# Layer-0 bias add, zeroing of G and clearing of the aggregate buffer redistributed over the engines

A Trainium2 kernel in raw Bass, reviewed for correctness before it was run.

## The reference

~~~python
import numpy as np
import jax
import jax.numpy as jnp
def _softmax(x, axis=-1):
    return jax.nn.softmax(x, axis=axis)
def _gelu(x):
    return jax.nn.gelu(x, approximate=True)
def _silu(x):
    return jax.nn.silu(x)
def _sigmoid(x):
    return jax.nn.sigmoid(x)
def _layernorm(x, axis=-1, eps=1e-05):
    m = jnp.mean(x, axis=axis, keepdims=True)
    v = jnp.var(x, axis=axis, keepdims=True)
    return (x - m) / jnp.sqrt(v + eps)
def _scatter_add(tgt, idx, src, axis=0):
    return tgt.at[idx].add(src)
def _segment_sum(src, seg, n):
    return jax.ops.segment_sum(src, seg, n)
kernel_name = 'mk_gnn_preln_d2_gnn_r8_348419'
def setup_inputs(seed: int=0):
    np.random.seed(seed)
    _w = jnp.asarray
    def _rec_inputs():
        import jax
        import jax.numpy as jnp
        _gk = jax.random.key(seed)
        x = -6.415e-05 + 1 * jax.random.normal(jax.random.fold_in(_gk, 1), (1250, 512), jnp.float32)
        _s = jax.random.randint(jax.random.fold_in(_gk, 2), (10000,), 0, 1250, jnp.int32)
        _d = jax.random.randint(jax.random.fold_in(_gk, 3), (10000,), 0, 1250, jnp.int32)
        _loop = jnp.arange(1250, dtype=jnp.int32)
        src = jnp.concatenate([_s, _d, _loop])
        dst = jnp.concatenate([_d, _s, _loop])
        _o = jnp.argsort(dst, stable=True)
        src = src[_o]
        dst = dst[_o]
        edge_attr_64 = 0.000279952 + 1.00013 * jax.random.normal(jax.random.fold_in(_gk, 12), (21250, 64), jnp.float32)
        edge_type_32 = jax.random.randint(jax.random.fold_in(_gk, 14), (21250,), 0, 32, jnp.int32)
        edge_weight1 = jax.random.uniform(jax.random.fold_in(_gk, 15), (21250, 1), jnp.float32, 0.0, 0.999996)
        return (x, src, dst, edge_attr_64, edge_type_32, edge_weight1)
    x, src, dst, edge_attr_64, edge_type_32, edge_weight1 = _rec_inputs()
    def _L0_gnn_setup():
        import jax, jax.numpy as jnp
        import numpy as np
        N_NODES = 2500
        N_EDGES = 40000
        IN_FEAT = 512
        OUT_FEAT = 512
        NUM_RELS = 32
        NUM_BASES = 8
        key = jax.random.key(seed)
        ks = jax.random.split(key, 8)
        x = jax.random.normal(ks[0], (N_NODES, IN_FEAT), dtype=jnp.float32)
        bases = jax.random.normal(ks[1], (NUM_BASES, IN_FEAT, OUT_FEAT), dtype=jnp.float32) * (1.0 / np.sqrt(IN_FEAT))
        w_comp = jax.random.normal(ks[2], (NUM_RELS, NUM_BASES), dtype=jnp.float32) * (1.0 / np.sqrt(NUM_BASES))
        h_bias = jnp.zeros((OUT_FEAT,), dtype=jnp.float32)
        norm = jax.random.uniform(ks[3], (N_EDGES, 1), dtype=jnp.float32)
        src = jax.random.randint(ks[4], (N_EDGES,), 0, N_NODES, dtype=jnp.int32)
        dst = jax.random.randint(ks[5], (N_EDGES,), 0, N_NODES, dtype=jnp.int32)
        etype = jnp.sort(jax.random.randint(ks[6], (N_EDGES,), 0, NUM_RELS, dtype=jnp.int32))
        return {'x': x, 'bases': bases, 'w_comp': w_comp, 'h_bias': h_bias, 'norm': norm, 'src': src, 'dst': dst, 'etype': etype}
    _L0_gnn_all = _L0_gnn_setup()
    _L0_gnn_in = {k: v for k, v in _L0_gnn_all.items() if k in ('bases', 'w_comp', 'h_bias')}
    del _L0_gnn_all
    def _L1_gnn_setup():
        import jax, jax.numpy as jnp
        import numpy as np
        N_NODES = 2500
        N_EDGES = 40000
        HIDDEN = 512
        EDGE_DIM = 64
        LN_EPS = 1e-05
        def mish(x):
            return x * jnp.tanh(jax.nn.softplus(x))
        key = jax.random.key(seed)
        ks = jax.random.split(key, 8)
        s = lambda fan_in: 1.0 / np.sqrt(fan_in)
        return {'x': jax.random.normal(ks[0], (N_NODES, HIDDEN), dtype=jnp.float32), 'edge_index': jax.random.randint(ks[1], (2, N_EDGES), 0, N_NODES, dtype=jnp.int64), 'edge_attr': jax.random.normal(ks[2], (N_EDGES, EDGE_DIM), dtype=jnp.float32), 'W1': jax.random.normal(ks[3], (2 * HIDDEN + EDGE_DIM, HIDDEN), dtype=jnp.float32) * s(2 * HIDDEN + EDGE_DIM), 'b1': jnp.zeros((HIDDEN,), dtype=jnp.float32), 'W2': jax.random.normal(ks[4], (HIDDEN, HIDDEN), dtype=jnp.float32) * s(HIDDEN), 'b2': jnp.zeros((HIDDEN,), dtype=jnp.float32), 'W3': jax.random.normal(ks[5], (2 * HIDDEN, HIDDEN), dtype=jnp.float32) * s(2 * HIDDEN), 'b3': jnp.zeros((HIDDEN,), dtype=jnp.float32), 'W4': jax.random.normal(ks[6], (HIDDEN, HIDDEN), dtype=jnp.float32) * s(HIDDEN), 'b4': jnp.zeros((HIDDEN,), dtype=jnp.float32), 'gamma': jnp.ones((HIDDEN,), dtype=jnp.float32), 'beta': jnp.zeros((HIDDEN,), dtype=jnp.float32)}
    _L1_gnn_all = _L1_gnn_setup()
    _L1_gnn_in = {k: v for k, v in _L1_gnn_all.items() if k in ('W1', 'b1', 'W2', 'b2', 'W3', 'b3', 'W4', 'b4', 'gamma', 'beta')}
    del _L1_gnn_all
    return {'x': x, 'src': src, 'dst': dst, 'edge_attr_64': edge_attr_64, 'edge_type_32': edge_type_32, 'edge_weight1': edge_weight1, 'L0_gnn_bases': _L0_gnn_in['bases'], 'L0_gnn_w_comp': _L0_gnn_in['w_comp'], 'L0_gnn_h_bias': _L0_gnn_in['h_bias'], 'L1_gnn_W1': _L1_gnn_in['W1'], 'L1_gnn_b1': _L1_gnn_in['b1'], 'L1_gnn_W2': _L1_gnn_in['W2'], 'L1_gnn_b2': _L1_gnn_in['b2'], 'L1_gnn_W3': _L1_gnn_in['W3'], 'L1_gnn_b3': _L1_gnn_in['b3'], 'L1_gnn_W4': _L1_gnn_in['W4'], 'L1_gnn_b4': _L1_gnn_in['b4'], 'L1_gnn_gamma': _L1_gnn_in['gamma'], 'L1_gnn_beta': _L1_gnn_in['beta']}
def reference(x, src, dst, edge_attr_64, edge_type_32, edge_weight1, L0_gnn_bases, L0_gnn_w_comp, L0_gnn_h_bias, L1_gnn_W1, L1_gnn_b1, L1_gnn_W2, L1_gnn_b2, L1_gnn_W3, L1_gnn_b3, L1_gnn_W4, L1_gnn_b4, L1_gnn_gamma, L1_gnn_beta):
    import jax
    import jax.numpy as jnp
    def _L0_gnn_ref(x, bases, w_comp, h_bias, norm, src, dst, etype):
        import jax, jax.numpy as jnp
        import numpy as np
        N_NODES = 2500
        N_EDGES = 40000
        IN_FEAT = 512
        OUT_FEAT = 512
        NUM_RELS = 32
        NUM_BASES = 8
        n_nodes = x.shape[0]
        weight = jnp.einsum('rb,bio->rio', w_comp, bases)
        h_rel = jnp.einsum('ni,rio->rno', x, weight)
        msg = h_rel[etype, src] * norm
        out = jax.ops.segment_sum(msg, dst, num_segments=n_nodes)
        out = out + h_bias
        return out
    def _L1_gnn_ref(x, edge_index, edge_attr, W1, b1, W2, b2, W3, b3, W4, b4, gamma, beta):
        import jax, jax.numpy as jnp
        import numpy as np
        N_NODES = 2500
        N_EDGES = 40000
        HIDDEN = 512
        EDGE_DIM = 64
        LN_EPS = 1e-05
        def mish(x):
            return x * jnp.tanh(jax.nn.softplus(x))
        src, dst = (edge_index[0], edge_index[1])
        edge_feat = jnp.concatenate([x[src], x[dst], edge_attr], axis=-1)
        h = mish(edge_feat @ W1 + b1)
        messages = mish(h @ W2 + b2)
        agg = jax.ops.segment_sum(messages, dst, num_segments=x.shape[0])
        u = mish(jnp.concatenate([x, agg], axis=-1) @ W3 + b3)
        out = u @ W4 + b4
        y = x + out
        mu = jnp.mean(y, axis=-1, keepdims=True)
        var = jnp.mean(jnp.square(y - mu), axis=-1, keepdims=True)
        return (y - mu) * jax.lax.rsqrt(var + LN_EPS) * gamma + beta
    edge_index = jnp.stack([src, dst])
    h = jnp.maximum(_layernorm(x, axis=-1), 0.0)
    x = x + _L0_gnn_ref(h, L0_gnn_bases, L0_gnn_w_comp, L0_gnn_h_bias, edge_weight1, src, dst, edge_type_32)
    h = jnp.maximum(_layernorm(x, axis=-1), 0.0)
    x = x + _L1_gnn_ref(h, edge_index, edge_attr_64, L1_gnn_W1, L1_gnn_b1, L1_gnn_W2, L1_gnn_b2, L1_gnn_W3, L1_gnn_b3, L1_gnn_W4, L1_gnn_b4, L1_gnn_gamma, L1_gnn_beta)
    return x
_drawn_inputs = setup_inputs
def setup_inputs(seed=0):
    import zlib
    import numpy as np
    out = dict(_drawn_inputs(seed))
    spreads = {'L0_gnn_h_bias': (0.0, 0.1),
     'L1_gnn_b1': (0.0, 0.1),
     'L1_gnn_b2': (0.0, 0.1),
     'L1_gnn_b3': (0.0, 0.567),
     'L1_gnn_b4': (0.0, 0.404),
     'L1_gnn_gamma': (1.0, 0.2),
     'L1_gnn_beta': (0.0, 0.1)}
    factors = {}
    for name, (base, spread) in spreads.items():
        noise = np.random.default_rng([zlib.crc32(name.encode()), seed]).standard_normal(out[name].shape)
        drawn = base * np.exp(spread * noise) if base else spread * noise
        out[name] = jnp.asarray(drawn.astype(out[name].dtype))
    for name, factor in factors.items():
        out[name] = (out[name] * factor).astype(out[name].dtype)
    return out
~~~

## The kernel before

This version passed the check below.

Parts that the change does not touch are left out, as marked.

~~~python
from contextlib import ExitStack
import concourse.bass as bass
from concourse import mybir
F32 = mybir.dt.float32
F32R = mybir.dt.float32r
I32 = mybir.dt.int32
ALU = mybir.AluOpType
ACT = mybir.ActivationFunctionType
AX_X = mybir.AxisListType.X
P = 128
N = 1250
E = 21250
D = 512
KC = D // P
ED = 64
R = 32
NB = 8
NP = 125
NT = N // NP
TG = 4
GROUPS = -(-E // (P * TG * 2)) * 2
T = GROUPS * TG
EPAD = T * P
FULL = E // P
REST = E - FULL * P
WN = 16
WINDOWS = -(-N // WN)
NPAD = N + WN
BR = ED
ROWS = 8
BANKS = 8
QT = P // R
TQ = T // QT
TCH = 21
CHUNKS = TQ // TCH
HALF = 512 // (QT * NB)
U_MAX = 1e18
EPS = 1e-5
# ... lines 39 to 41 left out
def carrier(eng, turns):
    return lambda: eng.sem_inc(turns, 1)
def gnn_kernel(nc, x, src_t, dst_t, dst_e, etype, norm_t, edge_attr, bases, w_comp, h_bias, w1, b1, w2, b2,
               w3, b3, w4, b4, gamma, beta, out):
    h0_rows = nc.dram_tensor("h0_rows", [N, D], F32, kind="Internal").ap()
    xa_rows = nc.dram_tensor("xa_rows", [N, D], F32, kind="Internal").ap()
    xb_parts = nc.dram_tensor("xb_parts", [NPAD, 2, D], F32, kind="Internal").ap()
# ... lines 49 to 54 left out
    with ExitStack() as whole:
        def sbuf(stack, name, shape, dt=F32):
            return stack.enter_context(nc.sbuf_tensor(name, shape, dt))
        def psum(stack, name, shape):
            return stack.enter_context(nc.psum_tensor(name, shape, F32))
        def sem(stack, name):
            return stack.enter_context(nc.semaphore(name))
# ... lines 62 to 68 left out
        ident = sbuf(whole, "ident", [P, P])
        x1 = sbuf(whole, "x1", [NP, NT, D])
        layer0 = whole.enter_context(ExitStack())
        coef = sbuf(layer0, "coef", [P, T + ROWS, NB])
        with ExitStack() as st:
            norm_sb = sbuf(st, "norm_sb", [P, T])
            wc = sbuf(st, "wc", [P, QT, NB])
            etype_b = sbuf(st, "etype_b", [P, CHUNKS, TCH * P], I32)
            type_hot = sbuf(st, "type_hot", [P, CHUNKS, TCH * P])
# ... lines 78 to 92 left out
            h0 = sbuf(st, "h0", [NP, NT, D])
            base_ps = psum(st, "base_ps", [P, 512])
            far_ps = psum(st, "far_ps", [P, 512])
            coef_ps = psum(st, "coef_ps", [P, CHUNKS, 2, 512])
            idx_in = sem(st, "idx_in")
            x_in = sem(st, "x_in")
            type_in = [sem(st, f"type_in{i}") for i in range(CHUNKS)]
            made = sem(st, "made")
            pads = sem(st, "pads")
            consts = sem(st, "consts")
            base_done = sem(st, "base_done")
            base_at = sem(st, "base_at")
            check = sem(st, "check")
            far_t = sem(st, "far_t")
            flag_at = sem(st, "flag_at")
            hot = sem(st, "hot")
            coef_mm = sem(st, "coef_mm")
            wc_in = sem(st, "wc_in")
            bias_in = sem(st, "bias_in")
            bias = sbuf(st, "bias0", [NP, D])
            stat = sem(st, "stat")
            std_at = sem(st, "std_at")
            norm_at = sem(st, "norm_at")
            h_at = sem(st, "h_at")
            h_out = sem(st, "h_out")
            with nc.Block() as block:
                @block.sync
                def _(eng):
                    eng.dma_start(dst_idx[:, :], dst_t).then_inc(idx_in, 16)
                    eng.dma_start(x1[:, :, :], x_v).then_inc(x_in, 16)
                    eng.dma_start(src_idx[:, :], src_t).then_inc(idx_in, 16)
                    eng.dma_start(norm_sb[:, :], norm_t).then_inc(idx_in, 16)
                    types = etype.rearrange("(c j q e) -> c q j e", c=CHUNKS, q=QT, e=P)
                    for c in range(CHUNKS):
                        for q in range(QT):
                            eng.dma_start(etype_b[q * R:(q + 1) * R, c, :].rearrange("p (j e) -> p j e", e=P),
                                          types[c, q].partition_broadcast(R)).then_inc(type_in[c], 16)
                    for t in range(0, NT, 2):
                        eng.wait_ge(h_at, t + 2)
                        eng.dma_start(h0_v[:, t:t + 2, :], h0[:, t:t + 2, :]).then_inc(h_out, 16)
                    eng.wait_ge(h_out, 16 * (NT // 2))
                @block.gpsimd
                def _(eng):
                    eng.memset(ident[:, :], 0.0).then_inc(made, 1)
# ... lines 137 to 145 left out
                def _(eng):
                    eng.memset(ones[:, :], 1.0).then_inc(consts, 1)
                    eng.memset(dst_rel[:, T:T + ROWS], -1.0).then_inc(consts, 1)
                    eng.memset(coef[:, T:T + ROWS, :], 0.0).then_inc(consts, 1)
                    eng.memset(far[:, :], 0.0).then_inc(consts, 1)
                    eng.memset(eps[:, :], EPS).then_inc(consts, 1)
# ... lines 152 to 167 left out
                    for t in range(NT):
                        eng.bn_stats(stats[:, t, :], x1[:, t, :]).then_inc(stat, 1)
                    for t in range(NT):
                        eng.wait_ge(stat, t + 1)
# ... lines 172 to 176 left out
                    eng.tensor_scalar(win_node[BR:BR + 2 * WN, :], base_ps[BR:BR + 2 * WN, 0:T],
                                      half_f[BR:BR + 2 * WN, :], -BR / 2, ALU.add, ALU.add)\
                        .then_inc(base_done, 1)
                    eng.wait_ge(check, 1)
                    eng.tensor_scalar(off[:, :], dst_rel[:, 0:T], -(WN - 1) / 2, None, ALU.add)\
                        .then_inc(check, 1)
                    eng.wait_ge(check, 2)
# ... lines 184 to 199 left out
                        eng.tensor_scalar(type_hot[:, c, :], etype_b[:, c, :], rel_id[:, :], None,
                                          ALU.is_equal).then_inc(hot, 1)
                    eng.wait_ge(std_at, 1)
                    eng.reciprocal(rstd[:, :], std[:, :]).then_inc(norm_at, 1)
                    eng.wait_ge(norm_at, 1)
                    for t in range(NT):
                        eng.tensor_scalar(h0[:, t, :], x1[:, t, :], mv[:, t, 0:1], rstd[:, t:t + 1],
                                          ALU.subtract, ALU.mult).then_inc(norm_at, 1)
                    for t in range(NT):
                        eng.wait_ge(norm_at, 2 + t)
                        eng.tensor_scalar(h0[:, t, :], h0[:, t, :], 0.0, None, ALU.max)\
                            .then_inc(h_at, 1)
                    eng.wait_ge(bias_in, 16)
                    for t in range(NT):
                        eng.wait_ge(norm_at, 2 + t)
                        eng.tensor_tensor(x1[:, t, :], x1[:, t, :], bias[:, :], ALU.add)
                    for c in range(CHUNKS):
                        for h in range(2):
                            g0, g1 = (0, HALF) if h == 0 else (HALF, TCH)
                            t0 = (c * TCH + g0) * QT
                            n = (g1 - g0) * QT
                            eng.wait_ge(coef_mm, 2 * c + h + 1)
                            eng.tensor_tensor(
                                coef[:, t0:t0 + n, :],
                                coef_ps[:, c, h, 0:n * NB].rearrange("p (t b) -> p t b", b=NB),
                                norm_sb[:, t0:t0 + n].unsqueeze(2).to_broadcast([P, n, NB]),
                                ALU.mult)
                @block.tensor
                def _(eng):
# ... lines 229 to 236 left out
                    for c in range(CHUNKS):
                        eng.wait_ge(hot, c + 1)
                        for g in range(TCH):
                            h, col = divmod(g, HALF)
                            mm = eng.matmul(coef_ps[:, c, h, col * QT * NB:(col + 1) * QT * NB],
                                            type_hot[:, c, g * P:(g + 1) * P],
                                            wc[:, :, :].rearrange("p q b -> p (q b)"),
                                            start=True, stop=True)
                            if g in (HALF - 1, TCH - 1):
                                mm.then_inc(coef_mm, 1)
                @block.scalar
                def _(eng):
                    eng.wait_ge(consts, 6)
                    for q in range(QT):
                        eng.dma_start(wc[q * R:(q + 1) * R, q, :], w_comp).then_inc(wc_in, 16)
                    eng.dma_start(bias[:, :], h_bias.partition_broadcast(NP)).then_inc(bias_in, 16)
                    eng.wait_ge(stat, 2 * NT)
                    eng.activation(std[:, :], mv[:, :, 1:2].squeeze(2), ACT.Sqrt, bias=eps[:, :])\
                        .then_inc(std_at, 1)
        with ExitStack() as st:
            G = sbuf(st, "G", [P, KC, NB, NPAD])
            with ExitStack() as st2:
                scatter_layer0(nc, st2, sbuf, psum, sem, G, h0_rows, src_idx, dst_idx, dst_row,
                               dst_rel, coef, iota, wide)
            with ExitStack() as st2:
                apply_bases(nc, st2, sbuf, psum, sem, G, bases, x1, coef)
        layer0.close()
        with ExitStack() as st:
            h1 = sbuf(st, "h1", [NP, NT, D])
            h1t = sbuf(st, "h1t", [P, KC, N])
            aggt = sbuf(st, "aggt", [P, KC, NPAD])
            w2_hi = sbuf(st, "w2_hi", [P, KC, D], F32R)
            w2_lo = sbuf(st, "w2_lo", [P, KC, D], F32R)
            wc_hi = sbuf(st, "wc_hi", [P, D], F32R)
            wx = sbuf(st, "wx", [P, TG, D], F32R)
            b2b = sbuf(st, "b2b", [P, D])
            edge_weights = (w2_hi, w2_lo, wc_hi, wx, b2b)
            with ExitStack() as st2:
                node_products(nc, st2, sbuf, psum, sem, x1, h1, h1t, aggt, edge_weights, ident, w1,
                              b1, w2, b2, xa_v, xb_v, xb_parts)
            with ExitStack() as st2:
                edge_mlp(nc, st2, sbuf, psum, sem, aggt, edge_weights, xa_rows, xb_parts, edge_attr,
                         src_idx, dst_idx, dst_e, dst_row, dst_rel, win_node, iota, ident, wide)
            with ExitStack() as st2:
                node_mlp(nc, st2, sbuf, psum, sem, x1, h1, h1t, aggt, ident, w3, b3, w4, b4, gamma,
                         beta, out_v)
def scatter_layer0(nc, st, sbuf, psum, sem, G, h0_rows, src_idx, dst_idx, dst_row, dst_rel, coef,
# ... lines 284 to 286 left out
    S = sbuf(st, "S", [P, ROWS, NB, WN])
    ps = psum(st, "l0_ps", [P, BANKS, KC * NB * WN])
    rows_in = [sem(st, f"rows_in{i}") for i in range(ROWS)]
    idx_at = sem(st, "l0_idx_at")
# ... lines 291 to 300 left out
    zero_at = sem(st, "zero_at")
    g_zero = sem(st, "g_zero")
    node = sbuf(st, "l0_node", [P, 1])
    def gather(eng, i, q, rows_free, per_tile, carry):
        if q % TG == 0:
            half = slice(q, q + TG)
            for k in range(q, q + TG):
                wait(eng, rows_in[k], 16 * i)
            eng.tensor_copy(idx[:, half], src_idx[:, bass.ds(ROWS * i + q, TG)]).then_inc(idx_at, 1)
            eng.wait_ge(idx_at, 2 * i + q // TG + 1)
        eng.wait_ge(rows_free, (ROWS * i + q + 1) * per_tile)
        carry()
        eng.indirect_dma_start(rows[:, q, :], None, h0_rows,
                               bass.IndirectOffsetOnAxis(ap=idx[:, q:q + 1], axis=0))\
            .then_inc(rows_in[q], 16)
    def gathers(eng, rows_free, per_tile):
        carry = carrier(eng, pool_turns)
        for q in range(ROWS):
            gather(eng, 0, q, rows_free, per_tile, carry)
        with eng.Fori(1, T // ROWS, 1) as i:
            for q in range(ROWS):
                gather(eng, i, q, rows_free, per_tile, carry)
    def products(eng, q, bank):
        for c in range(KC):
            mm = eng.matmul(ps[:, bank, c * NB * WN:(c + 1) * NB * WN],
                            rows[:, q, c * P:(c + 1) * P],
                            S[:, q, :, :].rearrange("p b n -> p (b n)"), start=True, stop=True)
        return mm
    def build_s(eng, t, q, node):
        return eng.scalar_tensor_tensor(
            S[:, q, :, :], iota[:, :].unsqueeze(1).to_broadcast([P, NB, WN]), node,
            coef[:, bass.ds(t, 1), :].squeeze(1).unsqueeze(2).to_broadcast([P, NB, WN]),
            ALU.is_equal, ALU.mult)
    def zero_part(part):
        half = slice(part * KC // 2, (part + 1) * KC // 2)
        return G[:, half, :, :].rearrange("p c b n -> p (c b n)")
    def add_to_g(eng, base, bank):
        window = G[:, :, :, bass.ds(base, WN)].rearrange("p c b n -> p (c b) n")
        return eng.tensor_tensor(window, window,
                                 ps[:, bank, :].rearrange("p (m n) -> p m n", n=WN), ALU.add)
    with nc.Block() as block:
        @block.gpsimd
        def _(eng):
            general = eng.value_load(wide[0:1, 0:1], min_val=0, max_val=1)
            with eng.If(general == 0):
                gathers(eng, mm_done, 1)
            with eng.Else():
                gathers(eng, w_mm, WINDOWS)
        @block.scalar
        def _(eng):
            eng.wait_ge(zero_at, 1)
            part = zero_part(1)
            n = part.shape[1]
            eng.activation(part, zero[:, :].to_broadcast([P, n]), ACT.Copy).then_inc(g_zero, 1)
        @block.tensor
        def _(eng):
# ... lines 357 to 376 left out
                            eng.wait_ge(w_add, n + 1)
                            products(eng, q, 0).then_inc(w_mm, 1)
        @block.vector
        def _(eng):
            eng.memset(zero[:, :], 0.0).then_inc(zero_at, 1)
            general = eng.value_load(wide[0:1, 0:1], min_val=0, max_val=1)
            with eng.If(general == 0):
                starts = [eng.alloc_register(f"l0_start{k}") for k in range(TG)]
                eng.sem_inc(added, BANKS)
                for k in range(ROWS):
                    build_s(eng, k, k, dst_rel[:, k:k + 1]).then_inc(s_at, 1)
                eng.memset(zero_part(0), 0.0).then_inc(g_zero, 1)
                eng.wait_ge(g_zero, 2)
                with eng.Fori(0, T // ROWS, 1) as i:
                    for half in range(2):
                        t0 = ROWS * i + half * TG
                        eng.reg_load(starts, dst_row[0:1, bass.ds(t0, TG)])
                        for k in range(TG):
                            eng.wait_ge(mm_done, ROWS + t0 + k + 1)
                            eng.wait_ge(added, BANKS + t0 + k)
                            start = eng.snap(starts[k], min_val=0, max_val=N - 1)
                            add_to_g(eng, start, half * TG + k).then_inc(added, 1)
                        for k in range(TG):
                            t = t0 + ROWS + k
                            build_s(eng, t, half * TG + k, dst_rel[:, bass.ds(t, 1)])\
                                .then_inc(s_at, 1)
            with eng.Else():
                eng.memset(zero_part(0), 0.0).then_inc(g_zero, 1)
                eng.wait_ge(g_zero, 2)
                eng.sem_inc(w_add, 1)
                with eng.Fori(0, T // ROWS, 1) as i:
                    for q in range(ROWS):
                        t = ROWS * i + q
                        eng.wait_ge(w_add, t * WINDOWS + 1)
                        eng.tensor_copy(node[:, :], dst_idx[:, bass.ds(t, 1)]).then_inc(w_node, 1)
                        with eng.Fori(0, WINDOWS, 1) as w:
                            n = t * WINDOWS + w
                            eng.wait_ge(w_node, n + t + 1)
                            build_s(eng, t, q, node[:, :]).then_inc(w_s, 1)
                            eng.wait_ge(w_s, n + 1)
                            eng.tensor_scalar(node[:, :], node[:, :], -float(WN), None, ALU.add)\
                                .then_inc(w_node, 1)
                            eng.wait_ge(w_mm, ROWS * WINDOWS + n + 1)
                            add_to_g(eng, w * WN, 0).then_inc(w_add, 1)
def apply_bases(nc, st, sbuf, psum, sem, G, bases, x1, coef):
    ROUNDS = 2
    TR = NT // ROUNDS
    W = TR * NP
    wb = coef[:, :, :].rearrange("p t b -> p (t b)")[:, 0:2 * D].rearrange("p (s n) -> p s n", s=2)
    wb_hi = sbuf(st, "wb_hi", [P, 2, D], F32R)
    wb_lo = sbuf(st, "wb_lo", [P, 2, D], F32R)
    g_hi = sbuf(st, "g_hi", [P, 2, W], F32R)
    g_lo = sbuf(st, "g_lo", [P, 2, W], F32R)
    ps = psum(st, "b_ps", [P, TR, D])
    wb_in = [sem(st, f"wb_in{i}") for i in range(2)]
    hi_at = sem(st, "bases_hi_at")
    lo_at = sem(st, "bases_lo_at")
    used = sem(st, "wb_used")
    got = sem(st, "got")
    pieces = NB * KC
    def rounds(eng, body):
        with eng.Fori(0, ROUNDS, 1) as r:
            body(r)
    def g_part(r, m):
        b, c = divmod(m, KC)
        return G[:, c, b, bass.ds(r * W, W)]
    with nc.Block() as block:
        @block.sync
        def _(eng):
            def body(r):
                for m in range(pieces):
                    b, c = divmod(m, KC)
                    eng.wait_ge(lo_at, 2 * (r * pieces + m) + 2)
                    eng.dma_start(wb[:, m % 2, :], bases[b, c * P:(c + 1) * P, :])\
                        .then_inc(wb_in[m % 2], 16)
            rounds(eng, body)
        @block.scalar
        def _(eng):
            def body(r):
                for m in range(pieces):
                    s = m % 2
                    eng.wait_ge(used, r * pieces + m + 1)
                    eng.activation(g_hi[:, s, :], g_part(r, m), ACT.Copy).then_inc(hi_at, 1)
                    eng.wait_ge(wb_in[s], 16 * (r * (pieces // 2) + m // 2 + 1))
                    eng.activation(wb_hi[:, s, :], wb[:, s, :], ACT.Copy).then_inc(hi_at, 1)
            rounds(eng, body)
        @block.tensor
        def _(eng):
            eng.sem_inc(used, 2)
            def body(r):
                for m in range(pieces):
                    s = m % 2
                    eng.wait_ge(lo_at, 2 * (r * pieces + m) + 6)
                    for k in range(TR):
                        if m == 0:
                            eng.wait_ge(got, r * TR + k + 1)
                        cols = slice(k * NP, (k + 1) * NP)
                        for n, (g, w) in enumerate(((g_hi, wb_hi), (g_hi, wb_lo), (g_lo, wb_hi))):
                            mm = eng.matmul(ps[0:NP, k, :], g[:, s, cols], w[:, s, :],
# ... lines 476 to 480 left out
        def _(eng):
            eng.sem_inc(lo_at, 4)
            eng.sem_inc(got, TR)
            def body(r):
                for m in range(pieces):
                    s = m % 2
                    eng.wait_ge(hi_at, 2 * (r * pieces + m) + 1)
                    eng.tensor_tensor(g_lo[:, s, :], g_part(r, m), g_hi[:, s, :].bitcast(F32),
                                      ALU.subtract).then_inc(lo_at, 1)
                    eng.wait_ge(hi_at, 2 * (r * pieces + m) + 2)
                    eng.tensor_tensor(wb_lo[:, s, :], wb[:, s, :], wb_hi[:, s, :].bitcast(F32),
                                      ALU.subtract).then_inc(lo_at, 1)
                eng.wait_ge(used, (r + 1) * pieces + 2)
                for k in range(TR):
                    own = x1[:, bass.ds(r * TR + k, 1), :].squeeze(1)
                    eng.tensor_tensor(own, own, ps[0:NP, k, :], ALU.add).then_inc(got, 1)
            rounds(eng, body)
def node_products(nc, st, sbuf, psum, sem, x1, h1, h1t, aggt, edge_weights, ident, w1, b1, w2, b2,
                  xa_v, xb_v, xb_parts):
    w2_hi, w2_lo, wc_hi, wx, b2b = edge_weights
    CH = 2 * KC
    w1ab = sbuf(st, "w1ab", [P, CH, D])
    w1_hi = sbuf(st, "w1_hi", [P, CH, D], F32R)
    w1_lo = sbuf(st, "w1_lo", [P, CH, D], F32R)
    raw2 = sbuf(st, "raw2", [P, KC, D])
    rawc = sbuf(st, "rawc", [P, D])
# ... lines 507 to 517 left out
    pad_b = sbuf(st, "pad_b", [WN, 2, D], F32R)
    tp = psum(st, "tp1", [P, 2, D])
    ps = psum(st, "ab_ps", [P, 4, D])
    w1_in = [sem(st, f"w1_in{a}") for a in range(2)]
    b1_in = sem(st, "b1_in")
# ... lines 523 to 526 left out
    std_at = sem(st, "std1_at")
    norm_at = sem(st, "norm1_at")
    h_at = sem(st, "h1_at")
    w1_hi_at = sem(st, "w1_hi_at")
# ... lines 531 to 542 left out
    with nc.Block() as block:
        @block.sync
        def _(eng):
            for a in range(2):
                eng.dma_start(w1ab[:, a * KC:(a + 1) * KC, :],
                              w1[a * D:(a + 1) * D, :].rearrange("(c p) n -> p c n", p=P))\
                    .then_inc(w1_in[a], 16)
            eng.dma_start(b1b[:, :], b1.partition_broadcast(NP)).then_inc(b1_in, 16)
            eng.dma_start(raw2[:, :, :], w2.rearrange("(c p) n -> p c n", p=P)).then_inc(edge_in, 16)
            eng.dma_start(b2b[:, :], b2.partition_broadcast(P)).then_inc(edge_in, 16)
            for half in range(2):
                eng.dma_start(rawc[half * ED:(half + 1) * ED, :], w1[2 * D:2 * D + ED, :])\
                    .then_inc(edge_in, 16)
            eng.wait_ge(pad_at, 2)
# ... lines 557 to 567 left out
        def _(eng):
            def h_part(t):
                eng.tensor_scalar(h1[:, t, :], x1[:, t, :], mv[:, t, 0:1], rstd[:, t:t + 1],
                                  ALU.subtract, ALU.mult).then_inc(norm_at, 1)
                eng.wait_ge(norm_at, 2 + t)
                eng.tensor_scalar(h1[:, t, :], h1[:, t, :], 0.0, None, ALU.max).then_inc(h_at, 1)
            def ht_low(t):
# ... lines 575 to 580 left out
            def rows_of(t):
# ... lines 582 to 586 left out
                eng.tensor_tensor(rows_b[:, t % 2, :], ps[0:NP, 2 * (t % 2) + 1, :], b1b[:, :],
                                  ALU.add).then_inc(ab_at, 1)
                eng.wait_ge(parts_at, 2 * t + 1)
                eng.tensor_tensor(parts_b[:, t % 2, 1, :], rows_b[:, t % 2, :],
# ... lines 591 to 593 left out
            for t in range(NT):
                eng.bn_stats(stats[:, t, :], x1[:, t, :]).then_inc(stat, 1)
            for t in range(NT):
                eng.wait_ge(stat, t + 1)
                eng.bn_aggr(mv[:, t, :], stats[:, t, :]).then_inc(stat, 1)
            eng.wait_ge(std_at, 1)
            eng.reciprocal(rstd[:, :], std[:, :]).then_inc(norm_at, 1)
            eng.wait_ge(norm_at, 1)
            h_part(0)
            h_part(1)
# ... lines 604 to 609 left out
            eng.memset(rows_b[:, 0, :], 0.0).then_inc(pad_at, 1)
            eng.wait_ge(pad_at, 1)
            eng.tensor_copy(pad_b[:, :, :], rows_b[0:WN, 0, :].unsqueeze(1).to_broadcast([WN, 2, D]))\
                .then_inc(pad_at, 1)
            eng.wait_ge(pad_at, 2)
            eng.wait_ge(b1_in, 16)
            for t in range(NT):
                if t + 2 < NT:
                    h_part(t + 2)
                if t + 1 < NT:
                    ht_low(t + 1)
                rows_of(t)
                if t == 2:
                    eng.memset(aggt[:, :, :].rearrange("p c n -> p (c n)"), 0.0)
                if t == 4:
                    eng.wait_ge(edge_hi, 2)
                    eng.tensor_tensor(w2_lo[:, :, :], raw2[:, :, :], w2_hi[:, :, :].bitcast(F32),
                                      ALU.subtract)
                if t == 6:
                    for k in range(TG):
                        eng.tensor_tensor(wx[0:ED, k, :], rawc[0:ED, :],
                                          wc_hi[0:ED, :].bitcast(F32), ALU.subtract)
        @block.scalar
        def _(eng):
            def high_part(t):
                eng.wait_ge(ab_at, 2 * t + 2)
                if t >= 2:
                    eng.wait_ge(ab_out[t % 2], 32 * (t // 2))
                eng.activation(parts_b[:, t % 2, 0, :], rows_b[:, t % 2, :], ACT.Copy)\
                    .then_inc(parts_at, 1)
            for n in range(CH):
                if n % KC == 0:
                    eng.wait_ge(w1_in[n // KC], 16)
                eng.activation(w1_hi[:, n, :], w1ab[:, n, :], ACT.Copy).then_inc(w1_hi_at, 1)
                if n == KC - 1:
                    eng.wait_ge(stat, 2 * NT)
                    eng.wait_ge(eps_at, 1)
                    eng.activation(std[:, :], mv[:, :, 1:2].squeeze(2), ACT.Sqrt, bias=eps[:, :])\
                        .then_inc(std_at, 1)
            for t in range(NT):
# ... lines 650 to 688 left out
def edge_mlp(nc, st, sbuf, psum, sem, aggt, edge_weights, xa_rows, xb_parts, edge_attr, src_idx,
             dst_idx, dst_e, dst_row, dst_rel, win_node, iota, ident, wide):
    w2_hi, w2_lo, wc_hi, wx, b2b = edge_weights
    GF = TG * D
    X = sbuf(st, "X", [P, 2, GF])
    XB = sbuf(st, "XB", [P, 2, D])
# ... lines 695 to 705 left out
    idx_b = sbuf(st, "idx_b", [P, 1], I32)
    pz1 = psum(st, "pz1", [P, 2, D])
    pt = psum(st, "pt", [P, 2, D])
    pz2 = psum(st, "pz2", [P, 2, D])
    pg = psum(st, "pg", [P, 2, D])
    ea_in = [sem(st, f"ea_in{i}") for i in range(2)]
    a_in = [sem(st, f"a_in{i}") for i in range(2)]
# ... lines 713 to 747 left out
    def grp(i, d):
        return 2 * i + d
    def tile(i, d, k):
        return 2 * TG * i + TG * d + k
    def count(i, d, per=16):
        return per * i + per * (d // 2 + 1)
    def steps(eng, step, first, last):
        lo, hi = 3, GROUPS - 4
# ... lines 756 to 763 left out
    def there(j, d):
        return j is None or 0 <= j + d < GROUPS
    def pe_program(eng, general):
        carry = carrier(eng, pe_turns)
# ... lines 768 to 788 left out
        def hidden_products(i, d, k):
# ... lines 790 to 792 left out
            for c in range(KC):
                for part, w in ((h_hi, w2_hi), (h_hi, w2_lo), (h_lo, w2_hi)):
                    mm = eng.matmul(pz2[:, k % 2, :], part[:, k % 2, c * P:(c + 1) * P], w[:, c, :],
                                    start=(n == 0), stop=(n == 3 * KC - 1))
                    n += 1
            mm.then_inc(z2_mm, 1)
        def window_products(s, k):
            for c in range(KC):
                mm = eng.matmul(pg[:, k % 2, c * WN:(c + 1) * WN], U2[:, s, k * D + c * P:k * D + (c + 1) * P],
                                one[:, s, k, :], start=True, stop=True)
            return mm
        def sum_products(i, d, k):
            if k == 0:
# ... lines 806 to 846 left out
    def act_program(eng, general):
        def act(func, u, d, source=None, bias=0.0):
            return eng.activation(u[:, d % 2, :], (u if source is None else source)[:, d % 2, :], func,
                                  bias=bias)
        def exp_1(i, d):
            eng.wait_ge(z1_at, tile(i, d, TG))
# ... lines 853 to 858 left out
        def ln(u, i, d, cut, done):
            eng.wait_ge(cut, grp(i, d) + 1)
            act(ACT.Ln, u, d, bias=1.0).then_inc(done, 1)
        def tanh(u, i, d, ln, done):
            eng.wait_ge(ln, grp(i, d) + 1)
# ... lines 864 to 891 left out
    def dve_program(eng, general):
        starts = [eng.alloc_register(f"l1_start{general}{k}") for k in range(TG)]
        def window_rows(i, d):
            s = d % 2
            eng.wait_ge(ea_in[s], count(i, d, 48))
            wait(eng, z1_mm, tile(i, d - 1, 0))
            hot = slice(BR, BR + 2 * WN)
            for k in range(TG):
                cols = slice(k * P, (k + 1) * P)
                op = eng.tensor_scalar(ea_n[hot, s, cols], dst_b[hot, s, cols],
                                       win_node[hot, bass.ds(tile(i, d, k), 1)], None,
                                       ALU.is_equal)
            op.then_inc(hot_at, 1)
        def preactivation(i, d, k):
# ... lines 906 to 910 left out
            own = X[:, d % 2, k * D:(k + 1) * D]
            eng.tensor_tensor(own, own, pz1[:, k % 2, :], ALU.add).then_inc(z1_at, 1)
        def cut(u, i, d, exp, done):
            eng.wait_ge(exp, grp(i, d) + 1)
# ... lines 915 to 923 left out
        def second_preactivation(i, d, k):
# ... lines 925 to 927 left out
            eng.wait_ge(z2_mm, t + 1)
            eng.tensor_tensor(X2[:, d % 2, k * D:(k + 1) * D], pz2[:, k % 2, :], b2b[:, :], ALU.add)\
                .then_inc(z2_at, 1)
        def one_hots(i, d):
            if general:
                return
            wait(eng, sum_mm, tile(i, d - 1, 0))
            for k in range(TG):
# ... lines 936 to 938 left out
        def add_window(k, base):
            window = aggt[:, :, bass.ds(base, WN)]
            return eng.tensor_tensor(window, window,
                                     pg[:, k % 2, 0:KC * WN].rearrange("p (c n) -> p c n", c=KC),
                                     ALU.add)
        def sum_up(i, d, k):
            t = tile(i, d, k)
# ... lines 946 to 951 left out
            else:
                eng.wait_ge(g_at, t * WINDOWS + 1)
                eng.tensor_copy(node[:, :], dst_idx[:, bass.ds(t, 1)]).then_inc(g_node, 1)
                with eng.Fori(0, WINDOWS, 1) as w:
# ... lines 956 to 959 left out
                    eng.wait_ge(g_one, n + 1)
                    eng.tensor_scalar(node[:, :], node[:, :], -float(WN), None, ALU.add)\
                        .then_inc(g_node, 1)
                    eng.wait_ge(g_mm, n + 1)
# ... lines 964 to 1012 left out
    def pool_program(eng, general):
# ... lines 1014 to 1029 left out
        def add_rows_of_nodes(i, d):
            s = d % 2
            eng.wait_ge(a_in[s], count(i, d, 64))
            for k in range(TG):
# ... lines 1034 to 1042 left out
                for h in range(2):
                    eng.tensor_tensor(own, own, XB[:, h, :], ALU.add).then_inc(xb_at, 1)
                    eng.wait_ge(xb_at, 2 * t + h + 1)
            eng.sem_inc(x_at, 1)
# ... lines 1047 to 1074 left out
    with nc.Block() as block:
        @block.sync
        def _(eng):
            starts = [eng.alloc_register(f"wx_start{k}") for k in range(TG)]
            def attributes(i, d):
# ... lines 1080 to 1082 left out
                cols = bass.ds(tile(i, d, 0) * P, TG * P)
                for half in range(2):
                    eng.dma_start(ea[half * ED:(half + 1) * ED, s, :], edge_attr[:, cols])\
                        .then_inc(ea_in[s], 16)
                eng.dma_start(dst_b[BR:BR + 2 * WN, s, :], dst_e[cols].partition_broadcast(2 * WN))\
                    .then_inc(ea_in[s], 16)
            def windows(i, d):
# ... lines 1090 to 1100 left out
            with eng.Fori(0, GROUPS // 2 - 1, 1) as i:
                for d in (2, 3):
                    attributes(i, d)
                    windows(i, d)
        @block.gpsimd
        def _(eng):
            branch(eng, pool_program)
# ... lines 1108 to 1116 left out
def node_mlp(nc, st, sbuf, psum, sem, x1, h1, h1t, aggt, ident, w3, b3, w4, b4, gamma, beta, out_v):
    turns = [(t, t + 1) for t in range(0, NT - 2, 2)] + [(NT - 2,), (NT - 1,)]
    NORM_A = 6
# ... lines 1120 to 1122 left out
    Z = sbuf(st, "Z", [NP, 2, 2, D])
    U = sbuf(st, "U", [NP, 2, 2, D])
# ... lines 1125 to 1129 left out
    eps = sbuf(st, "eps2", [NP, 1])
    p3 = psum(st, "p3", [P, 4, D])
    pt = psum(st, "pt3", [P, 2, D])
    p4 = psum(st, "p4", [P, 2, D])
    w3_in = [sem(st, f"w3_in{c}") for c in range(KC)]
    w4_in = sem(st, "w4_in")
# ... lines 1136 to 1157 left out
    def slot(t):
        for g, tiles in enumerate(turns):
            if t in tiles:
                return g % 2, tiles.index(t)
    def tiles_of(buf, g):
        return buf[:, g % 2, 0:len(turns[g]), :]
    with nc.Block() as block:
        @block.sync
        def _(eng):
# ... lines 1167 to 1171 left out
            for t in range(NT):
                eng.wait_ge(f3, t + 1)
                eng.dma_start(out_v[:, t, :], x1[:, t, :]).then_inc(stored, 16)
            eng.wait_ge(stored, 16 * NT)
        @block.tensor
# ... lines 1177 to 1213 left out
        def _(eng):
            for n, v in enumerate((b3, b4, gamma, beta)):
                eng.dma_start(rows[:, n, :], v.partition_broadcast(NP)).then_inc(rows_in[n], 16)
            def deviations(t0, t1):
                eng.wait_ge(aggr, t1)
                eng.activation(std[:, t0:t1], mv[:, t0:t1, 1:2].squeeze(2), ACT.Sqrt,
                               bias=eps[:, :]).then_inc(std_at, 1)
            eng.wait_ge(eps_at, 1)
            for g, tiles in enumerate(turns):
# ... lines 1223 to 1226 left out
                eng.wait_ge(cut, g + 1)
                eng.activation(tiles_of(U, g), tiles_of(U, g), ACT.Ln, bias=1.0).then_inc(l_at, 1)
                eng.wait_ge(l_at, g + 1)
                eng.activation(tiles_of(U, g), tiles_of(U, g), ACT.Tanh).then_inc(t_at, 1)
# ... lines 1231 to 1241 left out
        def _(eng):
# ... lines 1243 to 1262 left out
            def normalise(t0, t1):
                for t in range(t0, t1):
# ... lines 1265 to 1268 left out
                    eng.scalar_tensor_tensor(x1[:, t, :], h1[:, t, :], rstd[:, t:t + 1], x1[:, t, :],
                                             ALU.mult, ALU.add).then_inc(f3, 1)
            eng.memset(eps[:, :], EPS).then_inc(eps_at, 1)
            for n in range(4):
# ... lines 1273 to 1300 left out
def kernel(x, src, dst, edge_attr_64, edge_type_32, edge_weight1, L0_gnn_bases, L0_gnn_w_comp,
# ... lines 1302 to 1322 left out
    for name, a in given.items():
        a = np.ascontiguousarray(a)
        arrays[f"in_{name}"] = a
        args.append(nc.dram_tensor(f"in_{name}", a.shape, mybir.dt.from_np(a.dtype),
                                   kind="ExternalInput").ap())
    args.append(nc.dram_tensor("out_0", (N, D), F32, kind="ExternalOutput").ap())
# ... lines 1329 to 1332 left out
~~~

## The change

The change takes work off the Vector engine and gives it to the GpSimd engine where that engine is idle. The layer-0 bias is no longer added to `x1` in the first block: `apply_bases` loads it and GpSimd adds it while the matrix products run, with Vector waiting before it adds the products. The zero fill of `G` is cut into three parts for Vector, Scalar and GpSimd, and the zero fill of `aggt` in `node_products` moves to GpSimd.

~~~diff
--- before.py
+++ after.py
@@ -107,10 +107,8 @@
             flag_at = sem(st, "flag_at")
             hot = sem(st, "hot")
             coef_mm = sem(st, "coef_mm")
             wc_in = sem(st, "wc_in")
-            bias_in = sem(st, "bias_in")
-            bias = sbuf(st, "bias0", [NP, D])
             stat = sem(st, "stat")
             std_at = sem(st, "std_at")
             norm_at = sem(st, "norm_at")
             h_at = sem(st, "h_at")
@@ -208,12 +206,8 @@
                     for t in range(NT):
                         eng.wait_ge(norm_at, 2 + t)
                         eng.tensor_scalar(h0[:, t, :], h0[:, t, :], 0.0, None, ALU.max)\
                             .then_inc(h_at, 1)
-                    eng.wait_ge(bias_in, 16)
-                    for t in range(NT):
-                        eng.wait_ge(norm_at, 2 + t)
-                        eng.tensor_tensor(x1[:, t, :], x1[:, t, :], bias[:, :], ALU.add)
                     for c in range(CHUNKS):
                         for h in range(2):
                             g0, g1 = (0, HALF) if h == 0 else (HALF, TCH)
                             t0 = (c * TCH + g0) * QT
@@ -248,9 +242,8 @@
                 def _(eng):
                     eng.wait_ge(consts, 6)
                     for q in range(QT):
                         eng.dma_start(wc[q * R:(q + 1) * R, q, :], w_comp).then_inc(wc_in, 16)
-                    eng.dma_start(bias[:, :], h_bias.partition_broadcast(NP)).then_inc(bias_in, 16)
                     eng.wait_ge(stat, 2 * NT)
                     eng.activation(std[:, :], mv[:, :, 1:2].squeeze(2), ACT.Sqrt, bias=eps[:, :])\
                         .then_inc(std_at, 1)
         with ExitStack() as st:
@@ -258,9 +251,9 @@
             with ExitStack() as st2:
                 scatter_layer0(nc, st2, sbuf, psum, sem, G, h0_rows, src_idx, dst_idx, dst_row,
                                dst_rel, coef, iota, wide)
             with ExitStack() as st2:
-                apply_bases(nc, st2, sbuf, psum, sem, G, bases, x1, coef)
+                apply_bases(nc, st2, sbuf, psum, sem, G, bases, h_bias, x1, coef)
         layer0.close()
         with ExitStack() as st:
             h1 = sbuf(st, "h1", [NP, NT, D])
             h1t = sbuf(st, "h1t", [P, KC, N])
@@ -316,8 +309,9 @@
     def gathers(eng, rows_free, per_tile):
         carry = carrier(eng, pool_turns)
         for q in range(ROWS):
             gather(eng, 0, q, rows_free, per_tile, carry)
+        eng.memset(zero_part(2), 0.0).then_inc(g_zero, 1)
         with eng.Fori(1, T // ROWS, 1) as i:
             for q in range(ROWS):
                 gather(eng, i, q, rows_free, per_tile, carry)
     def products(eng, q, bank):
@@ -331,10 +325,11 @@
             S[:, q, :, :], iota[:, :].unsqueeze(1).to_broadcast([P, NB, WN]), node,
             coef[:, bass.ds(t, 1), :].squeeze(1).unsqueeze(2).to_broadcast([P, NB, WN]),
             ALU.is_equal, ALU.mult)
     def zero_part(part):
-        half = slice(part * KC // 2, (part + 1) * KC // 2)
-        return G[:, half, :, :].rearrange("p c b n -> p (c b n)")
+        cuts = [0, KC * NB * 3 // 8, KC * NB * 3 // 4, KC * NB]
+        return G[:, :, :, :].rearrange("p c b n -> p (c b) n")[:, cuts[part]:cuts[part + 1], :]\
+            .rearrange("p m n -> p (m n)")
     def add_to_g(eng, base, bank):
         window = G[:, :, :, bass.ds(base, WN)].rearrange("p c b n -> p (c b) n")
         return eng.tensor_tensor(window, window,
                                  ps[:, bank, :].rearrange("p (m n) -> p m n", n=WN), ALU.add)
@@ -385,9 +380,9 @@
                 eng.sem_inc(added, BANKS)
                 for k in range(ROWS):
                     build_s(eng, k, k, dst_rel[:, k:k + 1]).then_inc(s_at, 1)
                 eng.memset(zero_part(0), 0.0).then_inc(g_zero, 1)
-                eng.wait_ge(g_zero, 2)
+                eng.wait_ge(g_zero, 3)
                 with eng.Fori(0, T // ROWS, 1) as i:
                     for half in range(2):
                         t0 = ROWS * i + half * TG
                         eng.reg_load(starts, dst_row[0:1, bass.ds(t0, TG)])
@@ -401,9 +396,9 @@
                             build_s(eng, t, half * TG + k, dst_rel[:, bass.ds(t, 1)])\
                                 .then_inc(s_at, 1)
             with eng.Else():
                 eng.memset(zero_part(0), 0.0).then_inc(g_zero, 1)
-                eng.wait_ge(g_zero, 2)
+                eng.wait_ge(g_zero, 3)
                 eng.sem_inc(w_add, 1)
                 with eng.Fori(0, T // ROWS, 1) as i:
                     for q in range(ROWS):
                         t = ROWS * i + q
@@ -417,17 +412,20 @@
                             eng.tensor_scalar(node[:, :], node[:, :], -float(WN), None, ALU.add)\
                                 .then_inc(w_node, 1)
                             eng.wait_ge(w_mm, ROWS * WINDOWS + n + 1)
                             add_to_g(eng, w * WN, 0).then_inc(w_add, 1)
-def apply_bases(nc, st, sbuf, psum, sem, G, bases, x1, coef):
+def apply_bases(nc, st, sbuf, psum, sem, G, bases, h_bias, x1, coef):
     ROUNDS = 2
     TR = NT // ROUNDS
     W = TR * NP
     wb = coef[:, :, :].rearrange("p t b -> p (t b)")[:, 0:2 * D].rearrange("p (s n) -> p s n", s=2)
     wb_hi = sbuf(st, "wb_hi", [P, 2, D], F32R)
     wb_lo = sbuf(st, "wb_lo", [P, 2, D], F32R)
     g_hi = sbuf(st, "g_hi", [P, 2, W], F32R)
     g_lo = sbuf(st, "g_lo", [P, 2, W], F32R)
+    bias = sbuf(st, "bias0", [NP, D])
+    bias_in = sem(st, "bias0_in")
+    biased = sem(st, "biased")
     ps = psum(st, "b_ps", [P, TR, D])
     wb_in = [sem(st, f"wb_in{i}") for i in range(2)]
     hi_at = sem(st, "bases_hi_at")
     lo_at = sem(st, "bases_lo_at")
@@ -448,9 +446,15 @@
                     b, c = divmod(m, KC)
                     eng.wait_ge(lo_at, 2 * (r * pieces + m) + 2)
                     eng.dma_start(wb[:, m % 2, :], bases[b, c * P:(c + 1) * P, :])\
                         .then_inc(wb_in[m % 2], 16)
+            eng.dma_start(bias[:, :], h_bias.partition_broadcast(NP)).then_inc(bias_in, 16)
             rounds(eng, body)
+        @block.gpsimd
+        def _(eng):
+            eng.wait_ge(bias_in, 16)
+            for t in range(NT):
+                eng.tensor_tensor(x1[:, t, :], x1[:, t, :], bias[:, :], ALU.add).then_inc(biased, 1)
         @block.scalar
         def _(eng):
             def body(r):
                 for m in range(pieces):
@@ -490,8 +494,9 @@
                     eng.wait_ge(hi_at, 2 * (r * pieces + m) + 2)
                     eng.tensor_tensor(wb_lo[:, s, :], wb[:, s, :], wb_hi[:, s, :].bitcast(F32),
                                       ALU.subtract).then_inc(lo_at, 1)
                 eng.wait_ge(used, (r + 1) * pieces + 2)
+                eng.wait_ge(biased, NT)
                 for k in range(TR):
                     own = x1[:, bass.ds(r * TR + k, 1), :].squeeze(1)
                     eng.tensor_tensor(own, own, ps[0:NP, k, :], ALU.add).then_inc(got, 1)
             rounds(eng, body)
@@ -618,18 +623,19 @@
                     h_part(t + 2)
                 if t + 1 < NT:
                     ht_low(t + 1)
                 rows_of(t)
-                if t == 2:
-                    eng.memset(aggt[:, :, :].rearrange("p c n -> p (c n)"), 0.0)
                 if t == 4:
                     eng.wait_ge(edge_hi, 2)
                     eng.tensor_tensor(w2_lo[:, :, :], raw2[:, :, :], w2_hi[:, :, :].bitcast(F32),
                                       ALU.subtract)
                 if t == 6:
                     for k in range(TG):
                         eng.tensor_tensor(wx[0:ED, k, :], rawc[0:ED, :],
                                           wc_hi[0:ED, :].bitcast(F32), ALU.subtract)
+        @block.gpsimd
+        def _(eng):
+            eng.memset(aggt[:, :, :].rearrange("p c n -> p (c n)"), 0.0)
         @block.scalar
         def _(eng):
             def high_part(t):
                 eng.wait_ge(ab_at, 2 * t + 2)
~~~

## The check

The check is the build for the chip, then a run in the instruction-level simulator with its race detector on. The run must end, and the outputs must be finite and agree with the reference within bounds. The ways it can end:

A. it passes
B. a data race: two accesses to the same memory (SBUF, PSUM or DRAM) that nothing orders, a PSUM bank conflict among them
C. a semaphore race: a wait that different increments can meet, or an increment or clear that is not ordered with a wait and can change what the wait sees
D. deadlock or hang: instructions wait on each other for ever, whether the build finds the cycle, the simulator stops, or the run times out
E. NaN or inf turns up in an output or on the way
F. wrong values: finite, but they differ from the reference by more than the check allows
G. a read of memory that was never written or still holds another tile's data, or an access out of bounds
H. the build refuses the kernel: no space, an operand or instruction that the hardware rules do not allow, or a check of the builder such as low-precision accumulation
I. the chip stops the program with an error

## The review, before the run

**Bias into `x1` (new cross-engine pair).** GpSimd reads and writes `x1[:, t, :]` for ten tiles, each with `.then_inc(biased, 1)`. Vector then updates the same tiles with `ps`. `eng.wait_ge(biased, NT)` stands before the `for k in range(TR)` loop in both rounds. Ten increments exist and the wait asks for ten, so only all of them meet it; in round 1 it already holds. No other engine touches `x1` in that block. The GpSimd tiles are disjoint and all its operands start at partition 0, so its cores have no order problem.

**`bias`.** It has one writer, the sync DMA, with 16 on `bias_in`, and one reader behind `eng.wait_ge(bias_in, 16)`. The DMA is issued before `rounds(eng, body)`, so nothing in the loop can hold it back and no cycle arises. The bytes previously held `rows` or `S`, whose users end with the preceding block.

**First block after the removal.** Once loaded, `x1` is now only read there, so `h0` still comes from the raw input. `bias_in` ordered nothing but `bias`. The coefficient products still wait on `coef_mm`, and each half has its own bank.

**Zeroing `G`.** `KC * NB` is 32, so `cuts` is [0, 12, 24, 32]. Vector takes 12 rows, Scalar 12 and GpSimd 8, with no gap and no overlap. The merged view is contiguous: 15192, 15192 and 10128 elements. Part 2 is issued once in either branch, since both call `gathers`. Increments on `g_zero` are 1+1+1, and both Vector branches wait for 3. The first access, `add_to_g`, comes after that wait.

**Deadlock in the scatter.** GpSimd reaches the memset after eight gathers. These need `rows_in` at 0 and `rows_free` at up to 8 (or 8·79 in the general branch). Vector's waits start at `ROWS + t0 + k + 1` and `ROWS * WINDOWS + n + 1`, so those counts are pre-credited and do not depend on Vector. In the narrow branch Vector builds its eight S tiles before it waits on `g_zero`, so the tensor engine is not starved there.

**SBUF in `apply_bases`, worked out because `G` is huge.** `G` takes 162048 B per partition, `x1` 20480, `coef` 5632, `ident` 512. The local buffers are 8192 + 10000 + 2048 = 20240 B. The scatter phase beside the same `G` needs `rows` 16384 + `S` 4096 = 20480 B plus small tiles, and it already fitted. The moved bias therefore stays below the existing peak. PSUM is unchanged.

**`aggt` memset on GpSimd.** It has no increment; its consumer is Vector's `add_window` in the next block, with the block end between them. This was formerly a same-engine pair. In the existing code, too, Vector writes `w2_lo` without an increment and the tensor engine reads it in `edge_mlp`. The remaining assumption is that the block end also drains GpSimd. Inside `node_products` the visible code uses `aggt` for nothing else. The old memset at `t == 2`, in mid-pipeline, also argues against scratch use.

**Operands.** GpSimd sees only SBUF fp32: `tensor_tensor` with `ALU.add`, as in `pool_program`, and `memset`. No PSUM operand reaches it, which the Trainium skill's PSUM page forbids. Port sharing with Vector costs time only.

**Numerics.** The order is still (x + bias) + products. The call and the signature of `apply_bases` agree on the position of `h_bias`.

**Least trusted place:** the unsignalled `aggt` memset. Second is a possible clash with an unseen name or GpSimd body in the omitted lines. The visible Vector code does even small fills in `node_products` itself, which suggests GpSimd was unused there.

Chances: A 89%, B 4%, C 1%, D 1%, E 1%, F 1%, G 1%, H 2%, I 0%.

Forecast: A.

## The result

The version passed the check.

## Why

The run passed. What follows is read from the code; no run with a part left out isolates a single place.

**Bias against products on `x1`.** GpSimd adds the bias to ten tiles, and each add ends in `.then_inc(biased, 1)`. Vector adds `ps` to the same tiles only after `eng.wait_ge(biased, NT)`. NT is 10, so only all ten increments meet the wait, in either round. GpSimd itself waits only for `bias_in`, and that DMA stands before `rounds(eng, body)` in the sync body, behind no wait, so no cycle forms. Had the wait asked for `TR`, five increments would have let Vector into round 1's tiles while GpSimd might still be adding bias there, a race on `x1` (not run).

**Zero fill of `G`.** KC * NB is 32, so `cuts` is [0, 12, 24, 32]. The parts have 12, 12 and 8 rows of NPAD = 1266 elements and cover `G` once. Vector, Scalar and GpSimd each give one increment, and both Vector branches wait for `g_zero` at 3 before any `add_to_g`. A wait left at 2 could be met by any two of the three, and a window could be summed into bytes not yet zeroed (not run).

**Place of GpSimd's memset.** In `gathers` it stands after the first eight gathers and before `Fori(1, T // ROWS, 1)`. Those eight gathers ask for at most 8 * `per_tile` on `rows_free`. Vector's waits start at `ROWS + t0 + k + 1` and `ROWS * WINDOWS + n + 1`, which fits a starting credit of just that size. On that reading, the gathers before the memset need nothing that Vector gives after its wait on `g_zero`. Suppose the memset stood after the loop. In the GpSimd body the later gathers would then precede the memset; in the Vector body the wait on `g_zero` precedes all `add_to_g`. In the narrow branch, the gathers of i = 2 ask for `mm_done` of at least 17. Credit plus the products of the first eight S tiles gives 16, and the next tiles are built only after Vector's wait. GpSimd would wait for products that need Vector, and Vector for the memset (not run).

**`aggt`.** GpSimd's memset carries no increment, and the first reader shown is `add_window` in the next block. The visible order is the end of the block in `node_products`. `w2_lo`, too, is written there by Vector without an increment and used by the tensor engine in `edge_mlp`.

**Space.** With the bias, the local buffers of `apply_bases` come to 8192 + 10000 + 2048 = 20240 B per partition. `S` takes 4096 B, and `rows`, as its use suggests, 16384 B beside the same `G`. The build accepted it.

**Numerics.** Each element of `x1` still gets the bias first and the products second.

**Not settled.** Each `If` on `general` runs one side, and the result does not say which; the other side is not run. The starting credits on `mm_done` and `w_mm` lie in lines left out above. What a block end emits for GpSimd is also not shown; the pass is consistent with its ordering the `aggt` fill but does not prove it.

## On a chip

The pass does not show that the end of a block waits on the chip until GpSimd's unsignalled `aggt` fill has landed in SBUF. The Trainium skill's page "GPSIMD Engine Reference" says that completion gates whatever waits on the instruction's semaphore and does not hold back the next Pool instruction; what the block end emits is not shown. The added GpSimd and Vector overlap may also cost time through their shared SBUF ports, which the skill's page on SBUF describes, but no timing is shown.

## The review in hindsight

The forecast was right. The step that decided it was counting both new pairs with real numbers: "Ten increments exist and the wait asks for ten", and "1+1+1, and both Vector branches wait for 3". It also checked that GpSimd's memset is reachable before Vector needs it.

The point called least trusted, the unsignalled `aggt` memset, is indeed the one moved instruction with no semaphore of its own. The precedent it cites, `w2_lo`, concerns Vector as writer; the review said openly that the same for GpSimd remained an assumption.

Two steps are stated more firmly than they were proved. "The bytes previously held `rows` or `S`" supposes how the allocator places buffers. The starting credits were inferred from the waits' offsets, not from a line that grants them. Neither changed the verdict.

## What to carry to other kernels

When a fill or an add moves to another engine, find every earlier and later access to those bytes and name the semaphore or block end that now orders it, because program order on the old engine says nothing about the new one. Where it is a block end, check that it waits for the new engine's writes to complete. When one job is split over more engines, check that the parts cover the whole once and that every wait for the whole job, in every branch, rises by the new increments. Place the moved instruction among the engine's own waits, and check that none before it needs something that the engine waiting for it gives only after that wait.
